# A change to a kernel

A Trainium2 kernel in Tile for eight cores. Each change is traced through the code before it is run; then its result is given, and at the end why.

## The inputs

From the reference program:

~~~python
kernel_name = 'mk_prb_d1_jaxref_r4_431418'
~~~

The reference program's inputs, by name, type and shape, before any split over the cores:

~~~text
L0_attn_hidden_states: bfloat16 [8, 512, 512]
L0_attn_w_q: bfloat16 [512, 512]
L0_attn_w_kv: bfloat16 [64, 512]
L0_attn_w_proj: bfloat16 [512, 512]
L0_attn_b_proj: bfloat16 [512]
L0_ffn_gate_w: bfloat16 [32, 512]
L0_ffn_gate_bias: bfloat16 [32]
L0_ffn_fc1_w: bfloat16 [256, 512]
L0_ffn_fc2_w: bfloat16 [512, 256]
L0_ffn_w1: bfloat16 [32, 256, 256]
L0_ffn_w2: bfloat16 [32, 256, 256]
L0_ffn_shared_up_w: bfloat16 [1024, 512]
L0_ffn_shared_down_w: bfloat16 [512, 1024]
~~~

## The kernel

This version passes the check below.

~~~python
import numpy as np
import ml_dtypes
import concourse.tile as tile
import concourse.bass as bass
from concourse import mybir
from concourse.dve_ops import TENSOR_MUL_SAT, TENSOR_TENSOR_REDUCE_ADD_MIN
from concourse.libnrt import (PhysicalAddress, get_dma_mask_from_physical,
                              logical_to_physical_core_id)
F32 = mybir.dt.float32
BF = mybir.dt.bfloat16
FP16 = mybir.dt.float16
U16 = mybir.dt.uint16
U32 = mybir.dt.uint32
I32 = mybir.dt.int32
AF = mybir.ActivationFunctionType
ALU = mybir.AluOpType
AX = mybir.AxisListType
NBF = ml_dtypes.bfloat16
def input_shard_spec():
    return {"L0_attn_hidden_states": (("core_a", "core_b", "hbm"), None, None)}
def _tables():
    d = 32
    inv = 1.0 / 10000.0 ** (np.arange(0, d, 2, dtype=np.float32) / d)
    t = np.arange(512, dtype=np.float32)
    fr = np.einsum("i,j->ij", t, inv)
    fr = np.concatenate([fr, fr], -1)
    sb = (np.arange(0, d, 2, dtype=np.float32) + 0.4 * d) / (1.4 * d)
    pw = (t - 256) / 128
    sc = sb[None, :] ** pw[:, None]
    sc = np.concatenate([sc, sc], -1)
    sgn = np.concatenate([-np.ones(16), np.ones(16)])[None, :]
    cq, sq = np.cos(fr) * sc, np.sin(fr) * sc * sgn
    ck, sk = np.cos(fr) / sc / 32, np.sin(fr) / sc / 32 * sgn
    tb = np.stack([cq, sq, ck, sk], 1)
    return np.ascontiguousarray(
        tb.reshape(4, 128, 4, 32).transpose(1, 0, 2, 3)).astype(np.float32)
def kernel(tc, ins, outs):
    nc = tc.nc
    x = ins["L0_attn_hidden_states"][0]
    W = {k[3:]: v for k, v in ins.items()}
    of = outs[0].rearrange("b s f -> (b s) f")
    E = mybir.EngineType
    p_ = np.arange(128)
    cb = np.zeros((128, 768), np.float32)
    cb[:, 0:128] = np.eye(128)
    cb[:, 128:256] = p_[:, None] < p_[None, :]
    cb[:, 640:768] = np.triu(np.full((128, 128), -1e30), 1)
    ch = np.zeros((128, 184), np.float16)
    ch[:, 0:16] = np.arange(16)
    ch[:, 16:48] = np.arange(32) - 32
    ch[:, 48:176] = (p_[:, None] % 16 == p_[None, :] % 16)
    ch[:, 176:184] = (p_[:, None] // 16 == np.arange(8)[None, :])
    tb_ = _tables().reshape(128, 512).astype(NBF)
    c16_d = nc.inline_tensor(np.concatenate([cb.astype(NBF).view(np.uint16), tb_.view(np.uint16),
                                             ch.view(np.uint16)], 1), "c16_c")
    cf = np.zeros((128, 4 + 512), np.float32)
    cf[:, 0:4] = p_[:, None] + 128 * np.arange(4)[None, :]
    cf[:, 4:] = _tables().reshape(128, 512)
    cf_d = nc.inline_tensor(cf, "cf_c")
    with tc.sbuf_pool(name="s", bufs=1) as sp, tc.psum_pool(name="pa", bufs=1) as pa:
        def T(shape, dt, name, bufs=1, tag=None):
            return sp.tile(shape, dt, name=name, bufs=bufs, tag=tag or name)
        def PS(name, shape=(128, 512), dt=F32, tag="mm", bufs=None, pool=pa):
            bufs = bufs or {"mm": 2}.get(tag, 1)
            return pool.tile(list(shape), dt, name=name, tag=tag, bufs=bufs)
        man = tc.manual_schedule(engines={E.PE, E.Activation, E.DVE, E.SP, E.Pool})
        man.__enter__()
        def tload(dst, src):
            return nc.sync.dma_start_transpose(out=dst, in_=src)
        def loadT(name, src, cols, **kw):
            t = T([128, cols // 128, src.shape[0]], BF, name, **kw)
            tload(t[:], src)
            return t
        xs = T([128, 4, 512], BF, "xs")
        for b in range(4):
            (nc.sync if b < 2 else nc.scalar).dma_start(out=xs[:, b, :], in_=x[b * 128:(b + 1) * 128, :])
        xT = loadT("xT", x, 512, tag="b4")
        gT = loadT("gT", W["ffn_gate_w"][:, :], 512)
        cct = T([128, 1464], U16, "cct")
        nc.sync.dma_start(out=cct[:], in_=c16_d[:, :])
        cbt = cct[:, 0:768].bitcast(BF)
        tabh = cct[:, 768:1280].bitcast(BF).rearrange("p (b k d) -> p b k d", b=4, k=4)
        cht = cct[:, 1280:1464].bitcast(FP16)
        idn, tri = cbt[:, 0:128], cbt[:, 128:256]
        gbias = T([128, 32], BF, "gbias")
        nc.scalar.dma_start(out=gbias[:],
                            in_=W["ffn_gate_bias"].rearrange("(o e) -> o e", o=1).broadcast_to([128, 32]))
        ones = T([128, 128], BF, "ones")
        nc.vector.memset(ones[:], 1.0)
        warm = T([128, 1], F32, "warm")
        nc.vector.memset(warm[:], 1.0)
        epst = T([128, 2], F32, "epst")
        nc.vector.memset(epst[:, 0:1], 1e-5)
        nc.vector.memset(epst[:, 1:2], 1e-30)
        nc.scalar.preload_act_table_set("natural_log_exp_and_others")
        wkvT = loadT("wkvT", W["attn_w_kv"][:, :], 512)
        cft = T([128, 516], F32, "cft")
        nc.sync.dma_start(out=cft[:], in_=cf_d[:, :])
        tab = cft[:, 4:516].rearrange("p (b k d) -> p b k d", b=4, k=4)
        wqT = loadT("wqT", W["attn_w_q"][:, :], 512)
        fc1T = loadT("fc1T", W["ffn_fc1_w"][:, :], 512)
        upT = loadT("upT", W["ffn_shared_up_w"][:, :], 512)
        w1f = W["ffn_w1"].rearrange("e i l -> (e i) l")
        w2f = W["ffn_w2"].rearrange("e l i -> (e l) i")
        w1T = [[T([128, 2, 1024], BF, f"w1T{g}{i}") for i in range(2)] for g in range(4)]
        w2T = [[T([128, 2, 1024], BF, f"w2T{g}{i}") for i in range(2)] for g in range(4)]
        downT = T([128, 8, 512], BF, "downT", 1, "upT")
        fc2T = T([128, 2, 512], BF, "fc2T", 1, "fc1T")
        bpr = T([128, 512], BF, "bpr")
        def wload():
            for g in range(4):
                for i in range(2):
                    r0 = g * 2048 + i * 1024
                    yield tload(w1T[g][i][:], w1f[r0:r0 + 1024, :])
                    yield tload(w2T[g][i][:], w2f[r0:r0 + 1024, :])
                if g == 1:
                    yield nc.sync.dma_start(out=bpr[:], in_=W["attn_b_proj"].rearrange("(o e) -> o e", o=1)
                                            .broadcast_to([128, 512]))
                    yield tload(downT[:, 0:4, :], W["ffn_shared_down_w"][:, 0:512])
                    yield tload(downT[:, 4:8, :], W["ffn_shared_down_w"][:, 512:1024])
            yield tload(projT[:], W["attn_w_proj"][:, :])
            yield tload(fc2T[:], W["ffn_fc2_w"][:, :])
        wl = wload()
        def wnext(n):
            for _ in range(n):
                next(wl, None)
        wnext(3)
        gsc = T([128, 4, 8], F32, "gsc")
        nc.gpsimd.memset(gsc[:], -1e30)
        g2 = T([128, 4, 8], F32, "g2")
        nc.gpsimd.memset(g2[:], 3e38)
        idx = T([128, 136], U16, "idx")
        nc.gpsimd.memset(idx[:, 128:136], 0)
        idw = T([128, 40], U16, "idw")
        nc.gpsimd.memset(idw[:, 32:40], 0)
        sw = T([128, 2, 4, 128], BF, "sw")
        nc.gpsimd.memset(sw[:], 0.0)
        swT = T([128, 512, 2], BF, "swT")
        cidx = T([128, 4, 40], U16, "cidx")
        nc.gpsimd.memset(cidx[:], 0)
        vaug = T([128, 4, 33], BF, "vaug")
        nc.gpsimd.memset(vaug[:, :, 32:33], 1.0)
        yg = [T([128, 516, 2], BF, f"yg{g}") for g in range(4)]
        for g in range(4):
            nc.gpsimd.memset(yg[g][:], 0.0)
        st = T([128, 4, 6], F32, "st")
        mv = T([128, 4, 2], F32, "mv")
        rs = T([128, 4], F32, "rs")
        xn = T([128, 4, 512], BF, "xn", 1, "xnon")
        xnT = T([128, 4, 512], BF, "xnT")
        for b in range(4):
            nc.vector.bn_stats(out=st[:, b, :], in_=xs[:, b, :])
            nc.vector.bn_aggr(out=mv[:, b, :], in_=st[:, b, :])
        nc.scalar.activation(rs[:], mv[:, :, 1], AF.Ln, bias=epst[:, 0:1])
        nc.scalar.activation(rs[:], rs[:], AF.Exp, scale=-0.5)
        nb = T([128, 4], F32, "nb")
        nc.vector.scalar_tensor_tensor(nb[:], mv[:, :, 0], -1.0, rs[:], op0=ALU.mult, op1=ALU.mult)
        pb1_cm = tc.psum_pool(name="pb1", bufs=1)
        pb1 = pb1_cm.__enter__()
        GA = lambda name, shape, dt=F32: PS(name, shape, dt, tag="ga", bufs=2, pool=pb1)
        pg = GA("pg", (128, 5, 32))
        for c in range(4):
            nc.tensor.matmul(pg[:, 4, :], lhsT=ones[:], rhs=gT[:, c, :], start=(c == 0), stop=False,
                             skip_group_check=True)
        for b in range(4):
            for c in range(4):
                nc.tensor.matmul(pg[:, b, :], lhsT=xT[:, c, b * 128:(b + 1) * 128], rhs=gT[:, c, :],
                                 start=False, stop=(b == 3 and c == 3), skip_group_check=True)
        bce = lambda ap: ap.unsqueeze(2).broadcast_to([128, 4, 32])
        lg = T([128, 4, 32], F32, "lg")
        gs = T([128, 32], F32, "gs")
        tmp = T([128, 4, 32], F32, "tmpg")
        sg = T([128, 4, 32], F32, "sg")
        def normv(b):
            if b < 2:
                nc.scalar.activation(xn[:, b, :], xs[:, b, :], AF.Identity, bias=nb[:, b:b + 1], scale=rs[:, b:b + 1])
            else:
                nc.vector.tensor_scalar(xn[:, b, :], xs[:, b, :], mv[:, b, 0:1], rs[:, b:b + 1],
                                        op0=ALU.subtract, op1=ALU.mult)
        def norm(b):
            if b < 2:
                normv(b)
            pt = PS(f"xt{b}", (128, 4, 128), BF, tag="q", bufs=2, pool=pb1)
            for c in range(4):
                nc.tensor.transpose(pt[:, c, :], xn[:, b, c * 128:(c + 1) * 128], idn)
            return pt
        xt = {}
        for b in (2, 3):
            normv(b)
        for b in range(2):
            xt[b] = norm(b)
        nc.vector.tensor_copy(gs[:], pg[:, 4, :])
        nc.vector.tensor_tensor(tmp[:], gs[:].unsqueeze(1).broadcast_to([128, 4, 32]), bce(mv[:, :, 0]), ALU.mult)
        nc.vector.tensor_tensor(lg[:], pg[:, 0:4, :], tmp[:], ALU.subtract)
        nc.vector.tensor_tensor(lg[:], lg[:], bce(rs[:]), ALU.mult)
        nc.scalar.activation(sg[:], lg[:], AF.Exp, scale=-1.0)
        for b in range(4):
            if b > 1:
                xt[b] = norm(b)
            nc.scalar.copy(xnT[:, :, b * 128:(b + 1) * 128], xt[b][:])
        nc.vector.tensor_scalar(sg[:], sg[:], 1.0, None, op0=ALU.add)
        nc.vector.reciprocal(sg[:], sg[:])
        sb = T([128, 4, 32], F32, "sb")
        nc.vector.tensor_tensor(sb[:], sg[:], gbias[:].unsqueeze(1).broadcast_to([128, 4, 32]), ALU.add)
        hs = T([128, 8, 512], BF, "hs")
        upp = {}
        def up(i, tag, ev=True):
            p = upp[i] = PS(f"up{i}", tag=tag, pool=pa if tag != "pp" else psp)
            for c in range(4):
                nc.tensor.matmul(p[:], lhsT=upT[:, c, i * 128:(i + 1) * 128], rhs=xnT[:, c, :],
                                 start=(c == 0), stop=(c == 3))
            if ev:
                up_out(i)
        def up_out(i):
            p = upp[i]
            if i > 5:
                nc.vector.tensor_scalar(hs[:, i, :], p[:], 0.0, None, op0=ALU.max)
            else:
                nc.scalar.activation(hs[:, i, :], p[:], AF.Relu)
        def sq(i, dve):
            if dve:
                nc.vector.tensor_tensor(hs[:, i, :], hs[:, i, :], hs[:, i, :], ALU.mult)
            else:
                nc.scalar.activation(hs[:, i, :], hs[:, i, :], AF.Square)
        pk = PS("pk", (128, 4, 64), tag="mm")
        for b in range(4):
            for c in range(4):
                nc.tensor.matmul(pk[:, b, :], lhsT=xnT[:, c, b * 128:(b + 1) * 128], rhs=wkvT[:, c, :],
                                 start=(b == 0 and c == 0), stop=(b == 3 and c == 3), skip_group_check=True)
        kf = T([128, 4, 32], F32, "kf")
        nc.scalar.copy(kf[:], pk[:, :, 0:32])
        nc.scalar.copy(vaug[:, :, 0:32], pk[:, :, 32:64])
        pq, qf = {}, {}
        def qproj(b):
            pq[b] = PS(f"pq{b}", tag="q", pool=pb1, bufs=2)
            for c in range(4):
                nc.tensor.matmul(pq[b][:], lhsT=xnT[:, c, b * 128:(b + 1) * 128], rhs=wqT[:, c, :],
                                 start=(c == 0), stop=(c == 3))
            tag = "pb" if b in (0, 3) else "pT"
            qf[b] = T([128, 16, 32], BF if b < 3 else F32, f"qf{b}", 3, tag)
            nc.scalar.copy(qf[b][:].rearrange("p h d -> p (h d)"), pq[b][:])
        qproj(0)
        t8 = T([128, 16, 8], F32, "t8")
        for i in range(16):
            nc.vector.max(t8[:, i, :], sb[:, i // 4, (i % 4) * 8:(i % 4) * 8 + 8])
        t8v = t8[:].rearrange("p (b g) k -> p b g k", b=4)
        nc.vector.tensor_tensor(gsc[:, :, 0:4], t8v[:, :, :, 0], t8v[:, :, :, 1], ALU.add)
        g8 = T([128, 4, 8], F32, "g8")
        for b in range(4):
            nc.vector.max(g8[:, b, :], gsc[:, b, :])
        nc.vector.tensor_copy(g2[:, :, 0:2], g8[:, :, 0:2])
        gm = T([128, 4, 8], F32, "gm")
        for b in range(4):
            nc.vector.match_replace(gm[:, b, :], g2[:, b, :], gsc[:, b, :], -2e30)
        sel = T([128, 4, 4], BF, "sel")
        nc.vector.tensor_scalar(sel[:], gm[:, :, 0:4], -2e30, None, op0=ALU.is_equal)
        pr = GA("pr", (128, 5, 4))
        nc.tensor.matmul(pr[:, 0:4, :], lhsT=tri, rhs=sel[:], start=True, stop=False, skip_group_check=True)
        for b in range(3):
            nc.tensor.matmul(pr[:, b + 1:4, :], lhsT=ones[:],
                             rhs=sel[:, b:b + 1, :].broadcast_to([128, 3 - b, 4]),
                             start=False, stop=False, skip_group_check=True)
        for b in range(4):
            nc.tensor.matmul(pr[:, 4, :], lhsT=ones[:], rhs=sel[:, b, :], start=False, stop=(b == 3),
                             skip_group_check=True)
        qproj(3)
        xlp = T([128, 512, 2], BF, "xlp")
        def xlat(l):
            p = PS(f"xl{l}", tag=f"y{l}")
            for c in range(4):
                nc.tensor.matmul(p[:], lhsT=fc1T[:, c, l * 128:(l + 1) * 128], rhs=xnT[:, c, :],
                                 start=(c == 0), stop=(c == 3))
            nc.scalar.copy(xlp[:, :, l], p[:])
        xlat(0)
        qkT = T([128, 4, 5, 128], BF, "qkT")
        qk = [T([128, 640], BF, f"qk{b}") for b in range(4)]
        k1 = T([128, 2, 4, 32], F32, "k1", 3, "h")
        pl = nc.gpsimd
        pl.tensor_tensor(k1[:, 0], kf[:], tab[:, :, 2, :], ALU.mult)
        pl.tensor_tensor(k1[:, 1, :, 0:16], kf[:, :, 16:32], tab[:, :, 3, 0:16], ALU.mult)
        pl.tensor_tensor(k1[:, 1, :, 16:32], kf[:, :, 0:16], tab[:, :, 3, 16:32], ALU.mult)
        for b in range(4):
            pl.tensor_tensor(qk[b][:, 512:640].rearrange("p (j d) -> p j d", j=4),
                             k1[:, 0, b:b + 1, :].broadcast_to([128, 4, 32]),
                             k1[:, 1, b:b + 1, :].broadcast_to([128, 4, 32]), ALU.add)
        def rotary_ops(b, eng):
            dt, tb = (BF, tabh) if b < 3 else (F32, tab)
            q1 = T([128, 16, 32], dt, f"q1{b}", 3, "t")
            q2 = T([128, 16, 32], dt, f"q2{b}", 3, "h")
            pv = qf[b]
            bc = lambda k, lo, hi: tb[:, b, k, lo:hi].unsqueeze(1).broadcast_to([128, 16, hi - lo])
            yield eng.tensor_tensor(q1[:], pv[:], bc(0, 0, 32), ALU.mult)
            yield eng.tensor_tensor(q2[:, :, 0:16], pv[:, :, 16:32], bc(1, 0, 16), ALU.mult)
            yield eng.tensor_tensor(q2[:, :, 16:32], pv[:, :, 0:16], bc(1, 16, 32), ALU.mult)
            yield eng.tensor_tensor(qk[b][:, 0:512].rearrange("p (h d) -> p h d", d=32), q1[:], q2[:], ALU.add)
        def rotary(b, eng):
            for _ in rotary_ops(b, eng):
                pass
        def flip(b):
            tload(qkT[:, b], qk[b][:])
        rotary(3, nc.gpsimd)
        regs, shp, py, hh = {}, {}, {}, {}
        def load_counts(*engines):
            for en in engines:
                _, regs[en] = nc.values_load_multi_w_load_instructions(
                    cnti[0:1, 0:4], engines=[en], min_val=1, max_val=512,
                    skip_runtime_bounds_check_because="counts of 512 tokens, at least 1")
        def shapes():
            for g in range(4):
                n_pe, n_act, n_dve = regs[E.PE][g], regs[E.Activation][g], regs[E.DVE][g]
                sp1, sp2 = nc.tensor.shape_register(2 * g), nc.tensor.shape_register(2 * g + 1)
                nc.tensor.move_shape([sp1, sp2], [[(1, n_pe)], [(2, n_pe)]])
                sa1, sa2, sa3 = (nc.scalar.shape_register(3 * g + i) for i in range(3))
                nc.scalar.move_shape([sa1, sa2, sa3], [[(1, n_act), (512, 2)], [(1, n_act)], [(2, n_act)]])
                sv = (nc.vector.shape_register(2 * g), nc.vector.shape_register(2 * g + 1))
                nc.vector.move_shape(list(sv), [[(1, n_dve)], [(2, n_dve)]])
                shp[g] = (sp1, sp2, sa1, sa2, sa3, sv)
        msb = T([128, 4, 32], F32, "msb")
        gneg = T([128, 4, 4], F32, "gneg")
        v = T([128, 4, 4], F32, "v")
        m8 = T([128, 4, 8], F32, "m8")
        p16 = T([128, 4, 4], F32, "p16")
        c16 = T([128, 4, 4], F32, "c16")
        mk = T([128, 4, 32], F32, "mk")
        cw = T([128, 4, 32], F32, "cw")
        ws = T([128, 4], F32, "ws")
        b16 = T([128, 16, 32], FP16, "b16", 6, "swb")
        a16 = T([128, 16, 16], FP16, "a16")
        a16r = T([128, 16, 8, 16], FP16, "a16r", 3, "pT")
        nc.vector.tensor_scalar(gneg[:], gm[:, :, 0:4], -2e30, -1e30, op0=ALU.not_equal, op1=ALU.mult)
        nc.vector.tensor_tensor(msb[:].rearrange("p b (g k) -> p b g k", g=4),
                                sb[:].rearrange("p b (g k) -> p b g k", g=4),
                                gneg[:].unsqueeze(3).broadcast_to([128, 4, 4, 8]), ALU.add)
        for b in range(4):
            nc.vector.max(m8[:, b, :], msb[:, b, :])
        nc.vector.scalar_tensor_tensor(v[:], pr[:, 0:4, :], -512.0, sel[:], op0=ALU.add, op1=ALU.mult)
        for b in range(4):
            nc.vector.match_replace(mk[:, b, :], m8[:, b, :], msb[:, b, :], -2e30)
        nc.vector.tensor_scalar(p16[:], v[:], 0.0625, -0.46875, op0=ALU.mult, op1=ALU.add)
        nc.vector.scalar_tensor_tensor(cw[:], mk[:], -2e30, sg[:], op0=ALU.is_equal, op1=ALU.mult)
        nc.vector.tensor_scalar(c16[:], p16[:], 12582912.0, -12582912.0, op0=ALU.add, op1=ALU.add)
        nc.vector.tensor_reduce(ws[:], cw[:], axis=AX.X, op=ALU.add)
        nc.vector.scalar_tensor_tensor(p16[:], c16[:], -16.0, v[:], op0=ALU.mult, op1=ALU.add)
        nc.vector.reciprocal(ws[:], ws[:])
        nc.vector.tensor_tensor(a16[:], cht[:, 0:16].unsqueeze(1).broadcast_to([128, 16, 16]),
                                p16[:].rearrange("p b g -> p (b g)").unsqueeze(2).broadcast_to([128, 16, 16]),
                                ALU.is_equal)
        nc.vector.scalar_tensor_tensor(cw[:], cw[:], 2.5, bce(ws[:]), op0=ALU.mult, op1=ALU.mult)
        nc.scalar.activation(cw[:], cw[:], AF.Ln, bias=epst[:, 1:2])
        for l in range(2):
            nc.scalar.activation(sw[:, l].rearrange("p b (g z) -> p b g z", g=4)[:, :, :, 0:4],
                                 cw[:].rearrange("p b (g a l) -> p b g a l", g=4, l=2)[:, :, :, :, l], AF.Exp, scale=0.5)
        xlat(1)
        nc.vector.tensor_tensor(a16[:].rearrange("p (b g) m -> p b (g m)", b=4),
                                a16[:].rearrange("p (b g) m -> p b (g m)", b=4),
                                cft[:, 0:4].unsqueeze(2).broadcast_to([128, 4, 64]), ALU.mult)
        nc.vector.tensor_tensor(b16[:], cht[:, 16:48].unsqueeze(1).broadcast_to([128, 16, 32]),
                                c16[:].rearrange("p b g -> p (b g)").unsqueeze(2).broadcast_to([128, 16, 32]),
                                ALU.is_equal)
        for i in (0, 8):
            nc.vector.tensor_copy(a16r[:, i:i + 8],
                                  a16[:, i:i + 8, :].unsqueeze(2).broadcast_to([128, 8, 8, 16]))
        cnti = T([128, 4], I32, "cnti")
        nc.vector.tensor_scalar(cnti[:], pr[:, 4, :], 1.0, None, op0=ALU.max)
        xpos = T([128, 4, 4, 8], FP16, "xpos")
        nc.vector.tensor_tensor(xpos[:].rearrange("p g b j -> p b g j"),
                                cht[:, 176:184].unsqueeze(1).unsqueeze(1).broadcast_to([128, 4, 4, 8]),
                                v[:].unsqueeze(3).broadcast_to([128, 4, 4, 8]), ALU.mult)
        pw = [PS(f"pw{l}", (128, 4, 128), BF, tag="mm") for l in range(2)]
        for l in range(2):
            for b in range(4):
                nc.tensor.transpose(pw[l][:, b, :], sw[:, l, b, :], idn)
            (nc.vector.tensor_copy, nc.scalar.copy)[l](swT[:, :, l], pw[l][:].rearrange("p b t -> p (b t)"))
        pi = GA("pi", (128, 128))
        for b in range(4):
            for g in range(4):
                nc.tensor.matmul(pi[:, g * 32:(g + 1) * 32],
                                 lhsT=a16r[:, b * 4 + g].rearrange("p a b -> p (a b)"),
                                 rhs=b16[:, b * 4 + g, :], start=(b == 0 and g == 0), stop=(b == 3 and g == 3),
                                 skip_group_check=True)
        qproj(1)
        qproj(2)
        r0 = rotary_ops(0, nc.vector)
        for g in range(4):
            nc.vector.tensor_copy(idw[32 * g:32 * g + 32, 0:32], pi[32 * g:32 * g + 32, g * 32:(g + 1) * 32])
        nc.vector.tensor_copy(idx[:, 0:128], pi[:])
        for _ in r0:
            pass
        flip(0)
        wnext(1)
        load_counts(E.PE, E.Activation)
        pc = GA("pc", (128, 128))
        nc.tensor.matmul(pc[:], lhsT=cht[:, 48:176], rhs=xpos[:].rearrange("p g b j -> p (g b j)"),
                         start=True, stop=True)
        up(0, "y0")
        up(1, "y1")
        nc.vector.tensor_scalar(cidx[:, :, 0:32], pc[:].rearrange("p (g c) -> p g c", g=4), 512.0, None, op0=ALU.add)
        rotary(1, nc.vector)
        flip(1)
        rotary(2, nc.vector)
        xg = T([128, 4, 516, 2], BF, "xg")
        swg = T([128, 516, 2], BF, "swg")
        nc.gpsimd.indirect_copy(out=swg[:].rearrange("p s l -> p (s l)").bitcast(F32),
                                data=swT[:].rearrange("p s l -> p (s l)").bitcast(F32),
                                idxs=idw[:, 0:33], i_know_this_is_slow=True)
        rw = [swg] + [T([128, 512, 2], BF, f"rw{a}") for a in range(1, 4)]
        for a in range(1, 4):
            nc.sync.dma_start(out=rw[a][0:128:32], in_=swg[a:128:32, 0:512, :])
        flip(2)
        flip(3)
        wnext(1)
        for g in range(4):
            nc.gpsimd.indirect_copy(out=xg[:, g].rearrange("p s l -> p (s l)").bitcast(F32),
                                    data=xlp[:].rearrange("p s l -> p (s l)").bitcast(F32),
                                    idxs=idx[:, g * 32:g * 32 + 33], i_know_this_is_slow=True)
        swb = []
        for g in range(4):
            for a in range(4):
                t = T([128, 512, 2], BF, f"swb{g}{a}", 6, "swb")
                nc.gpsimd.partition_broadcast(t[:].rearrange("p s l -> p (s l)"),
                                              rw[a][32 * g:32 * g + 1, 0:512, :].rearrange("p s l -> p (s l)"))
                swb.append(t)
        nc.gpsimd.tensor_tensor(warm[:], warm[:], warm[:], ALU.add)
        pb1_cm.__exit__(None, None, None)
        projT = T([128, 4, 512], BF, "projT", 1, "xnT")
        ps_cm = tc.psum_pool(name="pb2", bufs=1, reuse_waits="tile")
        psp = ps_cm.__enter__()
        on = T([128, 4, 512], BF, "on", 1, "xnon")
        oT = T([128, 4, 4, 128], BF, "oT", 1, "wqT")
        def bank(name, tag, shape=(128, 512), dt=F32):
            if tag == "s":
                return PS(name, shape, dt, "s", 3, psp)
            return PS(name, shape, dt, tag, pool=psp if tag == "pp" else pa)
        def scores(*units, tags=None):
            jobs = []
            for i, m in enumerate(units):
                B, j = bs[m // 4], m % 4
                nm = f"s{B.b}_{B.n}_{j}"
                B.ps[j] = bank(nm, tags[i] if tags else "y1" if B.late and j == 0 else "s")
                jobs.append([(B, j, u) for u in range(B.U)])
            for i in range(4):
                for job in jobs:
                    for B, j, u in job[i:i + 1]:
                        nk = B.nk
                        nc.tensor.matmul(B.ps[j][:, u * nk:(u + 1) * nk],
                                         lhsT=qkT[32 * j:32 * j + 32, B.b, B.n * B.U + u, :],
                                         rhs=qkT[32 * j:32 * j + 32, 0:B.b + 1, 4, :], start=True, stop=True)
        late = [0]
        class Batch:
            def __init__(self, b, n):
                self.b, self.n, self.nk = b, n, 128 * (b + 1)
                self.U = {0: 4, 1: 2, 2: 1, 3: 1}[b]
                self.late = b == 2 and n > 0
                self.ps, self.pbs, self.pTs, self.pfs = {}, {}, {}, {}
            def softmax(self, j):
                U, nk, b2 = self.U, self.nk, self.b == 2
                if not self.late and j == 0:
                    self.pb = T([128, U, 4, nk], BF, f"pb{self.b}{self.n}", 3, "pb")
                ms = []
                for u in range(U):
                    s1 = self.ps[j][:, u * nk:(u + 1) * nk]
                    nmx = T([128, 1], F32, f"nmx{self.b}{self.n}{u}{j}", 8, "nmx")
                    nc.vector.custom_op(TENSOR_TENSOR_REDUCE_ADD_MIN, out=s1, in0=s1,
                                        in1=cbt[:, 768 - nk:768], s0=3e38, s1=-1.0,
                                        accum_out=nmx[:])
                    ms.append((s1, nmx))
                    if u < U - 1 or b2:
                        yield
                if self.late:
                    pb = self.pbs[j] = T([128, 1, nk], BF, f"pb{self.b}{self.n}{j}", 3, "th"[late[0] % 2])
                    late[0] += 1
                else:
                    pb = self.pb[:, :, j, :]
                for u, (s1, nmx) in enumerate(ms):
                    nc.scalar.activation(pb[:, u, :], s1, AF.Exp, bias=nmx[:], scale=-1.0)
            def flip_pe(self, j, tag):
                p = self.pfs[j] = bank(f"fl{self.b}{self.n}{j}", tag, (128, 3, 128), BF)
                for kb in range(3):
                    nc.tensor.transpose(p[:, kb, :], self.pbs[j][:, 0, kb * 128:(kb + 1) * 128], idn)
            def flip_out(self, j, eng):
                if not self.pTs:
                    self.pT = T([128, 4, 3, 128], BF, f"pT{self.b}{self.n}", 1, f"w2T{self.n}0")
                t = self.pTs[j] = self.pT[:, j]
                eng(t, self.pfs[j][:])
            def flip(self):
                b, n, U = self.b, self.n, self.U
                self.pT = T([128, U * 4, b + 1, 128], BF, f"pT{b}{n}", 3, "pT")
                nc.sync.dma_start_transpose(out=self.pT[:].rearrange("p h k q -> p (h k) q"),
                                            in_=self.pb[:].rearrange("p u j k -> p (u j k)"))
            def av(self, w=0, heads=None, tag="pp"):
                b, n, U = self.b, self.n, self.U
                u0, u1 = 2 * w, min(2 * w + 2, U)
                nh = 4 * (u1 - u0)
                heads = range(nh) if heads is None else heads
                if heads[0] == 0:
                    self.po = bank(f"po{b}{n}{w}", tag, (128, nh, 33))
                po = self.po
                for h in heads:
                    for kb in range(b + 1):
                        nc.tensor.matmul(po[:, h, :], lhsT=self.pTs[h][:, kb, :] if self.late
                                         else self.pT[:, u0 * 4 + h, kb, :], rhs=vaug[:, kb, :],
                                         start=(h == 0 and kb == 0), stop=(h == nh - 1 and kb == b),
                                         skip_group_check=True)
            def av_out(self, w=0):
                b, n, U, po = self.b, self.n, self.U, self.po
                u0, u1 = 2 * w, min(2 * w + 2, U)
                nh = 4 * (u1 - u0)
                rc = T([128, 8], F32, f"rc{b}{n}{w}", 2, "rc")
                nc.vector.reciprocal(rc[:, 0:nh], po[:, :, 32])
                h0 = (n * U + u0) * 4
                nc.vector.tensor_tensor(
                    on[:, b, h0 * 32:(h0 + nh) * 32].rearrange("p (h d) -> p h d", d=32), po[:, :, 0:32],
                    rc[:, 0:nh].unsqueeze(2).broadcast_to([128, nh, 32]), ALU.mult)
            def out_t(self, cs, tag="pp"):
                b = self.b
                pt = self.pt = bank(f"ot{b}{self.n}", tag, (128, 4, 128), BF)
                for c in cs:
                    nc.tensor.transpose(pt[:, c, :], on[:, b, c * 128:(c + 1) * 128], idn)
            def out_c(self, cs):
                nc.scalar.copy(oT[:, self.b, cs[0]:cs[-1] + 1], self.pt[:, cs[0]:cs[-1] + 1, :])
        def ffn1(x_):
            g, e = divmod(x_, 8)
            sp1, sp2, sa1, sa2, sa3, sv = shp[g]
            o = (e % 4) * 256
            t = T([128, 2, 512], BF, f"t{x_}", 3, "t")
            h = hh[x_] = T([128, 2, 512], BF, f"h{x_}", 3, "h")
            for i in range(2):
                if i:
                    yield
                p = PS(f"u{x_}{i}")
                for l in range(2):
                    nc.tensor.matmul(p[:].shape_from_register(sp1),
                                     lhsT=w1T[g][e // 4][:, l, o + i * 128:o + i * 128 + 128],
                                     rhs=xg[:, g, 0:512, l].shape_from_register(sp2),
                                     start=(l == 0), stop=(l == 1))
                nc.vector.custom_op(TENSOR_MUL_SAT, out=t[:, i, :].shape_from_register(sv[0]),
                                    in0=p[:].shape_from_register(sv[0]),
                                    in1=swb[4 * g + e // 2][:, 0:512, e % 2].shape_from_register(sv[1]),
                                    s0=3e38, s1=0.0)
            nc.scalar.activation(h[:].shape_from_register(sa1), t[:].shape_from_register(sa1), AF.Square)
        def ffn2(x_):
            g, e = divmod(x_, 8)
            sp1, sp2, sa1, sa2, sa3, sv = shp[g]
            o = (e % 4) * 256
            if e == 0:
                py[g] = [PS(f"py{g}{l}", tag=f"y{l}") for l in range(2)]
            for l in range(2):
                for i in range(2):
                    nc.tensor.matmul(py[g][l][:].shape_from_register(sp1),
                                     lhsT=w2T[g][e // 4][:, i, o + l * 128:o + l * 128 + 128],
                                     rhs=hh[x_][:, i, :].shape_from_register(sp1),
                                     start=(e == 0 and i == 0), stop=(e == 7 and i == 1))
        def yout(g):
            sp1, sp2, sa1, sa2, sa3, sv = shp[g]
            nc.scalar.activation(yg[g][:, 0:512, 0].shape_from_register(sa3),
                                 py[g][0][:].shape_from_register(sa2), AF.Copy)
            if g < 3:
                nc.scalar.activation(yg[g][:, 0:512, 1].shape_from_register(sa3),
                                     py[g][1][:].shape_from_register(sa2), AF.Copy)
            else:
                nc.vector.tensor_copy(yg[g][:, 0:512, 1].shape_from_register(sv[1]),
                                      py[g][1][:].shape_from_register(sv[0]))
        acc = [T([128, 2, 512], F32, f"acc{i}", 1, f"w1T0{i}") for i in range(2)]
        dn = {}
        def down(b, part, parts=2):
            if part == 0:
                dn[b] = bank(f"dn{b}", "pp" if b != 2 else "y0")
            p, w = dn[b], 8 // parts
            for c in range(w * part, w * part + w):
                nc.tensor.matmul(p[:], lhsT=hs[:, c, b * 128:(b + 1) * 128], rhs=downT[:, c, :],
                                 start=(c == 0), stop=(c == 7 and b != 2))
        def down_out(b):
            nc.vector.tensor_tensor(acc[b // 2][:, b % 2, :], dn[b][:], xs[:, b, :], ALU.add)
        def bias(b):
            nc.gpsimd.tensor_tensor(acc[b // 2][:, b % 2, :], acc[b // 2][:, b % 2, :], bpr[:], ALU.add)
        yab = T([128, 2, 516, 2], BF, "yab", 1, "b4")
        ylT = T([128, 512, 2], BF, "ylT", 1, "xlp")
        def gather(g):
            nc.gpsimd.indirect_copy(out=yab[:, g % 2].rearrange("p s l -> p (s l)").bitcast(F32),
                                    data=yg[g][:].rearrange("p s l -> p (s l)").bitcast(F32),
                                    idxs=cidx[:, g, 0:33], i_know_this_is_slow=True)
        def join(g):
            a = yab[:, 0, 0:512, :] if g == 1 else ylT[:]
            (nc.vector if g > 1 else nc.gpsimd).tensor_tensor(ylT[:], a, yab[:, g % 2, 0:512, :], ALU.add)
        outp = {}
        def proj(b, cs=range(4), stop=False, tag="mm"):
            if b not in outp:
                outp[b] = bank(f"out{b}", tag)
            for c in cs:
                nc.tensor.matmul(outp[b][:], lhsT=oT[:, b, c, :], rhs=projT[:, c, :], start=(c == 0 and b != 2),
                                 stop=stop)
        tok = T([128, 1], F32, "tok")
        gath = [[T([128, 4, 512], BF, f"gath{b}{i}", 1, t) for i, t in enumerate(ts)] for b, ts in enumerate((
            ("w1T10", "w1T11"), ("w2T00", "w2T01"), ("w1T20", "w1T21"), ("w2T11", "w2T21")))]
        order = (0, 1, 3, 2)
        def fc2(b, stop=True):
            for c in range(2):
                nc.tensor.matmul(outp[b][:], lhsT=ylT[:, b * 128:(b + 1) * 128, c], rhs=fc2T[:, c, :],
                                 start=False, stop=(stop and c == 1))
        def finish(b):
            nc.vector.tensor_tensor(xs[:, b, :], outp[b][:], xs[:, b, :] if b == 2 else acc[b // 2][:, b % 2, :],
                                    ALU.add)
            nc.sync.dma_start(out=of[b * 128:(b + 1) * 128, :], in_=xs[:, b, :])
        bs = [Batch(0, 0)] + [Batch(1, n) for n in range(2)] + [Batch(2, n) for n in range(4)] + \
             [Batch(3, n) for n in range(4)]
        ALL = (0, 1, 2, 3)
        def flip_pe(m, tag):
            bs[m // 4].flip_pe(m % 4, tag)
        def flip_out(m, eng):
            bs[m // 4].flip_out(m % 4, eng)
        def ttr(m):
            sms[m] = bs[m // 4].softmax(m % 4)
            next(sms[m])
        def ex(m):
            next(sms[m], None)
        sms = {}
        def step(m, k, mid=None):
            B, j = (-1, -1) if m is None else divmod(m, 4)
            sm = iter(()) if m is None else bs[B].softmax(j)
            f1 = iter(()) if k is None else ffn1(k)
            next(sm, None)
            if mid is not None:
                mid()
            next(f1, None)
            for _ in sm:
                pass
            for _ in f1:
                pass
            if j == 3 and not bs[B].late:
                bs[B].flip()
        scores(0, 1)
        up(2, "mm", False)
        step(0, None)
        up_out(2)
        up(3, "mm")
        up(4, "y0")
        scores(2, 3)
        step(1, None)
        load_counts(E.DVE)
        shapes()
        up(5, "y1")
        up(6, "pp", False)
        up(7, "y0", False)
        step(2, None)
        step(3, None)
        up_out(6)
        up_out(7)
        scores(28, 4)
        wnext(2)
        pe_, out_ = {}, {}
        for i, k in enumerate((14, 15, 19, 20, 23, 24)):
            pe_[k] = (lambda i=i: down((0, 1, 3)[i // 2], i % 2))
            if i % 2:
                out_[k + 1] = (lambda i=i: down_out((0, 1, 3)[i // 2]))
        def plan_av(k, B, w=0):
            pe_[k] = lambda: bs[B].av(w)
            out_[k + 1] = lambda: bs[B].av_out(w)
        plan_av(4, 0, 0)
        plan_av(6, 0, 1)
        pe_[8] = lambda: bs[0].out_t(ALL)
        out_[9] = lambda: bs[0].out_c(ALL)
        plan_av(10, 7)
        plan_av(17, 1)
        plan_av(21, 8)
        plan_av(26, 9)
        for k in range(32):
            c = k // 4
            m = (28 + 2 * c, 4 + c, 29 + 2 * c, None)[k % 4]
            early = k % 8 == 1 and k > 1
            if early:
                ffn2(k - 2)
                yout(k // 8 - 1)
            step(m, k, out_.get(k))
            if k == 0:
                scores(29)
            if m is None:
                if k < 31:
                    scores(30 + 2 * c, 5 + c, 31 + 2 * c)
                else:
                    scores(12, 13, 14)
                if k in (7, 11):
                    for i in range(k - 7, k - 3):
                        sq(i, i % 2 == 1)
            if k in pe_:
                pe_[k]()
            if k > 1 and not early:
                ffn2(k - 2)
            if k % 2 == 1:
                wnext(1)
            if k == 20:
                gather(0)
                gather(1)
                join(1)
                bias(0)
            if k == 28:
                gather(2)
                bias(1)
                bias(3)
        wnext(30)
        def bias2():
            outp[2] = dn[2]
            nc.tensor.matmul(outp[2][:], lhsT=ones[0:1, :], rhs=bpr[0:1, :], start=False, stop=False)
        ffn2(30)
        step(12, None)
        step(13, None)
        join(2)
        ffn2(31)
        yout(3)
        gather(3)
        nc.gpsimd.memset(tok[:], 0.0)
        scores(15, 16)
        ttr(14)
        ttr(15)
        ex(14)
        ex(15)
        bs[3].flip()
        proj(0, (0, 1), tag="mm")
        ttr(16)
        down(2, 0, 4)
        ex(16)
        scores(17, 18, tags=("s", "pp",))
        down(2, 1, 4)
        ttr(18)
        ttr(17)
        scores(19, 20, tags=("mm", "s",))
        proj(0, (2, 3))
        ex(18)
        down(2, 2, 4)
        bs[2].av(tag="s")
        join(3)
        ex(17)
        ttr(20)
        ttr(19)
        fc2(0)
        flip_pe(16, "y1")
        ex(20)
        bs[2].av_out()
        scores(27, tags=("pp",))
        flip_out(16, nc.scalar.copy)
        flip_pe(17, "s")
        flip_pe(18, "s")
        finish(0)
        bs[10].av(tag="s")
        flip_out(17, nc.scalar.copy)
        flip_out(18, nc.vector.tensor_copy)
        bs[2].out_t(ALL, "y1")
        ex(19)
        bs[10].av_out()
        scores(21, 22, tags=("s", "mm",))
        ttr(22)
        bs[2].out_c(ALL)
        down(2, 3, 4)
        ttr(27)
        ttr(21)
        scores(23, 24, tags=("mm", "s",))
        ttr(24)
        ex(22)
        flip_pe(19, "y1")
        proj(1, (0, 1), tag="s")
        flip_out(19, nc.vector.tensor_copy)
        ex(27)
        ttr(23)
        flip_pe(20, "mm")
        proj(1, (2, 3))
        ex(21)
        fc2(1)
        ex(24)
        flip_pe(22, "pp")
        flip_pe(27, "y1")
        ex(23)
        flip_out(20, nc.vector.tensor_copy)
        finish(1)
        bs[3].av(tag="s")
        bs[10].out_t(ALL, "s")
        flip_pe(23, "mm")
        flip_out(27, nc.scalar.copy)
        bs[10].out_c(ALL)
        flip_pe(21, "s")
        bs[3].av_out()
        bs[4].av(tag="y1")
        flip_out(21, nc.scalar.copy)
        scores(25, 26, tags=("mm", "s",))
        flip_out(22, nc.vector.tensor_copy)
        proj(3, (0, 1), tag="s")
        flip_out(23, nc.scalar.copy)
        proj(3, (2, 3))
        ttr(25)
        flip_pe(24, "mm")
        ttr(26)
        ex(25)
        fc2(3)
        bs[3].out_t((0,), "mm")
        flip_out(24, nc.scalar.copy)
        bias2()
        bs[4].av_out()
        bs[5].av(tag="pp")
        fc2(2, False)
        ex(26)
        finish(3)
        bs[5].av_out()
        flip_pe(26, "y1")
        flip_pe(25, "mm")
        bs[3].out_c((0,))
        flip_out(25, nc.vector.tensor_copy)
        bs[4].out_t((1,), "s")
        flip_out(26, nc.scalar.copy)
        bs[6].av(0, (0, 1, 2), "s")
        bs[6].av(0, (3,))
        proj(2, (0,))
        bs[5].out_t((2,), "mm")
        bs[4].out_c((1,))
        proj(2, (1,))
        bs[6].av_out()
        bs[6].out_t((3,), "y1")
        bs[5].out_c((2,))
        bs[6].out_c((3,))
        proj(2, (2,))
        proj(2, (3,), True)
        finish(2)
        ps_cm.__exit__(None, None, None)
        man.__exit__(None, None, None)
        allg = [g[:] for gs_ in gath for g in gs_]
        with tc.collective(replica_groups=[list(range(8))], shared_outs=allg + [tok[:]], sems=4) as cc:
            for arm in tc.SwitchCoreId([E.Pool], n=512):
                rank = arm.logical % 8
                root = logical_to_physical_core_id(arm.logical - rank, arm.node_id_4 & 1, trn_type="TRN2")
                if rank:
                    pad = PhysicalAddress.from_phys(root, node_id=arm.node_id_4)
                    mask = get_dma_mask_from_physical(arm.pa.phys, root)
                    for b in order:
                        cc.remote_dma(gath[b][rank // 4][:, rank % 4, :], xs[:, b, :], remote_sem=cc.sems[b],
                                      pid=pad.pnc, routing_id=pad.rid, dma_engine_mask=mask)
                else:
                    tot = 0
                    cc.wait_entry_barrier(synchronizes=allg)
                    for r in range(1, 8):
                        ph = logical_to_physical_core_id(arm.logical + r, arm.node_id_4 & 1, trn_type="TRN2")
                        tot += bin(get_dma_mask_from_physical(ph, root)).count("1")
                    for b in order:
                        cc.wait_inc(cc.sems[b], tot, acquire=[g[:] for g in gath[b]])
                        for i in range(2):
                            nc.gpsimd.dma_start(out=outs[0][max(1, 4 * i):4 * i + 4, b * 128:(b + 1) * 128, :]
                                                .rearrange("r p f -> p r f"), in_=gath[b][i][:, 1 - i:4, :])
~~~

## The check

Each version is built for the chip and then run in the instruction-level simulator with its race detector on. The run must end, and the outputs must be finite and agree with the reference within bounds. A version can fail by a data race, a semaphore race, a deadlock, NaN or inf, wrong values, a read of memory that it has not written, or a refusal by the build. The simulator fills memory that was never written with NaN and refuses most reads of bytes that still belong to an earlier tile. Tile gives a tile its slot at its first write; tiles of one tag take their slots in the order in which the code first writes them, while other ready work may be reordered; a deadlock over slots is found when the kernel is built.

## Change 1, to the kernel above

~~~diff
--- before.py
+++ after.py
@@ -564,11 +564,11 @@
         dn = {}
         def down(b, part, parts=2):
             if part == 0:
-                dn[b] = bank(f"dn{b}", "pp" if b != 2 else "y0")
+                dn[b] = bank(f"dn{b}", "pp")
             p, w = dn[b], 8 // parts
             for c in range(w * part, w * part + w):
                 nc.tensor.matmul(p[:], lhsT=hs[:, c, b * 128:(b + 1) * 128], rhs=downT[:, c, :],
-                                 start=(c == 0), stop=(c == 7 and b != 2))
+                                 start=(c == 0), stop=(c == 7))
         def down_out(b):
             nc.vector.tensor_tensor(acc[b // 2][:, b % 2, :], dn[b][:], xs[:, b, :], ALU.add)
         def bias(b):
@@ -583,22 +583,26 @@
             a = yab[:, 0, 0:512, :] if g == 1 else ylT[:]
             (nc.vector if g > 1 else nc.gpsimd).tensor_tensor(ylT[:], a, yab[:, g % 2, 0:512, :], ALU.add)
         outp = {}
-        def proj(b, cs=range(4), stop=False, tag="mm"):
-            if b not in outp:
+        def proj(b, cs, tag=None, stop=False):
+            first = tag is not None
+            if first:
                 outp[b] = bank(f"out{b}", tag)
             for c in cs:
-                nc.tensor.matmul(outp[b][:], lhsT=oT[:, b, c, :], rhs=projT[:, c, :], start=(c == 0 and b != 2),
-                                 stop=stop)
+                nc.tensor.matmul(outp[b][:], lhsT=oT[:, b, c, :], rhs=projT[:, c, :], start=(first and c == cs[0]),
+                                 stop=(stop and c == cs[-1]))
         tok = T([128, 1], F32, "tok")
         gath = [[T([128, 4, 512], BF, f"gath{b}{i}", 1, t) for i, t in enumerate(ts)] for b, ts in enumerate((
             ("w1T10", "w1T11"), ("w2T00", "w2T01"), ("w1T20", "w1T21"), ("w2T11", "w2T21")))]
         order = (0, 1, 3, 2)
-        def fc2(b, stop=True):
+        def fc2(b, tag=None, stop=False):
+            first = tag is not None
+            if first:
+                outp[b] = bank(f"out{b}", tag)
             for c in range(2):
                 nc.tensor.matmul(outp[b][:], lhsT=ylT[:, b * 128:(b + 1) * 128, c], rhs=fc2T[:, c, :],
-                                 start=False, stop=(stop and c == 1))
+                                 start=(first and c == 0), stop=(stop and c == 1))
         def finish(b):
-            nc.vector.tensor_tensor(xs[:, b, :], outp[b][:], xs[:, b, :] if b == 2 else acc[b // 2][:, b % 2, :],
+            nc.vector.tensor_tensor(xs[:, b, :], outp[b][:], acc[b // 2][:, b % 2, :],
                                     ALU.add)
             nc.sync.dma_start(out=of[b * 128:(b + 1) * 128, :], in_=xs[:, b, :])
         bs = [Batch(0, 0)] + [Batch(1, n) for n in range(2)] + [Batch(2, n) for n in range(4)] + \
@@ -648,10 +652,10 @@
         scores(28, 4)
         wnext(2)
         pe_, out_ = {}, {}
-        for i, k in enumerate((14, 15, 19, 20, 23, 24)):
-            pe_[k] = (lambda i=i: down((0, 1, 3)[i // 2], i % 2))
+        for i, k in enumerate((14, 15, 19, 20, 23, 24, 28, 29)):
+            pe_[k] = (lambda i=i: down((0, 1, 3, 2)[i // 2], i % 2))
             if i % 2:
-                out_[k + 1] = (lambda i=i: down_out((0, 1, 3)[i // 2]))
+                out_[k + 1] = (lambda i=i: down_out((0, 1, 3, 2)[i // 2]))
         def plan_av(k, B, w=0):
             pe_[k] = lambda: bs[B].av(w)
             out_[k + 1] = lambda: bs[B].av_out(w)
@@ -696,10 +700,9 @@
                 gather(2)
                 bias(1)
                 bias(3)
+            if k == 30:
+                bias(2)
         wnext(30)
-        def bias2():
-            outp[2] = dn[2]
-            nc.tensor.matmul(outp[2][:], lhsT=ones[0:1, :], rhs=bpr[0:1, :], start=False, stop=False)
         ffn2(30)
         step(12, None)
         step(13, None)
@@ -708,114 +711,109 @@
         yout(3)
         gather(3)
         nc.gpsimd.memset(tok[:], 0.0)
-        scores(15, 16)
         ttr(14)
+        scores(15, 16, tags=("s", "s",))
+        scores(17, 18, tags=("y0", "y1",))
         ttr(15)
+        proj(0, (0, 1), tag="mm")
         ex(14)
+        bs[2].av(tag="s")
+        ttr(18)
         ex(15)
         bs[3].flip()
-        proj(0, (0, 1), tag="mm")
         ttr(16)
-        down(2, 0, 4)
-        ex(16)
-        scores(17, 18, tags=("s", "pp",))
-        down(2, 1, 4)
-        ttr(18)
         ttr(17)
-        scores(19, 20, tags=("mm", "s",))
         proj(0, (2, 3))
         ex(18)
-        down(2, 2, 4)
-        bs[2].av(tag="s")
         join(3)
+        ex(16)
         ex(17)
+        scores(19, 20, tags=("s", "pp",))
         ttr(20)
+        bs[10].av(tag="y1")
+        ex(20)
         ttr(19)
-        fc2(0)
-        flip_pe(16, "y1")
-        ex(20)
+        fc2(0, stop=True)
+        flip_pe(18, "s")
         bs[2].av_out()
-        scores(27, tags=("pp",))
-        flip_out(16, nc.scalar.copy)
-        flip_pe(17, "s")
-        flip_pe(18, "s")
+        flip_pe(16, "pp")
+        flip_pe(20, "mm")
         finish(0)
-        bs[10].av(tag="s")
+        bs[2].out_t(ALL, "s")
+        ex(19)
+        scores(21, 22, tags=("s", "y0",))
+        flip_out(18, nc.scalar.copy)
+        flip_out(16, nc.vector.tensor_copy)
+        bs[2].out_c(ALL)
+        scores(23, 24, tags=("mm", "s",))
+        bs[10].av_out()
+        flip_pe(17, "pp")
+        fc2(1, tag="y1")
+        ttr(21)
+        ttr(23)
+        proj(1, (0, 1))
+        flip_pe(19, "s")
+        ttr(24)
+        ex(21)
+        proj(1, (2, 3), stop=True)
+        flip_out(20, nc.vector.tensor_copy)
+        ex(23)
+        scores(27, tags=("s",))
+        ttr(22)
+        bs[10].out_t(ALL, "mm")
+        ex(24)
         flip_out(17, nc.scalar.copy)
-        flip_out(18, nc.vector.tensor_copy)
-        bs[2].out_t(ALL, "y1")
-        ex(19)
-        bs[10].av_out()
-        scores(21, 22, tags=("s", "mm",))
-        ttr(22)
-        bs[2].out_c(ALL)
-        down(2, 3, 4)
+        flip_out(19, nc.vector.tensor_copy)
+        scores(25, 26, tags=("mm", "s",))
+        ex(22)
+        bs[3].av(tag="y0")
+        bs[10].out_c(ALL)
+        finish(1)
+        flip_pe(21, "s")
+        flip_pe(24, "y1")
         ttr(27)
-        ttr(21)
-        scores(23, 24, tags=("mm", "s",))
-        ttr(24)
-        ex(22)
-        flip_pe(19, "y1")
-        proj(1, (0, 1), tag="s")
-        flip_out(19, nc.vector.tensor_copy)
         ex(27)
-        ttr(23)
-        flip_pe(20, "mm")
-        proj(1, (2, 3))
-        ex(21)
-        fc2(1)
-        ex(24)
-        flip_pe(22, "pp")
-        flip_pe(27, "y1")
-        ex(23)
-        flip_out(20, nc.vector.tensor_copy)
-        finish(1)
-        bs[3].av(tag="s")
-        bs[10].out_t(ALL, "s")
-        flip_pe(23, "mm")
+        bs[3].av_out()
+        fc2(3, tag="mm")
+        ttr(26)
+        flip_pe(23, "pp")
+        ex(26)
+        flip_out(24, nc.vector.tensor_copy)
+        proj(3, (2, 3))
+        flip_pe(22, "y0")
+        ttr(25)
+        bs[4].av(tag="s")
+        proj(3, (0, 1), stop=True)
+        ex(25)
+        flip_out(21, nc.scalar.copy)
+        flip_pe(26, "mm")
+        flip_pe(25, "s")
+        flip_out(22, nc.vector.tensor_copy)
+        bs[4].av_out()
+        flip_pe(27, "y0")
+        flip_out(23, nc.scalar.copy)
+        finish(3)
+        bs[3].out_t((0,), "pp")
+        flip_out(25, nc.vector.tensor_copy)
+        flip_out(26, nc.scalar.copy)
+        bs[5].av(tag="s")
+        bs[4].out_t((1,), "mm")
+        bs[6].av(0, (0, 1, 2), "mm")
+        bs[5].av_out()
         flip_out(27, nc.scalar.copy)
-        bs[10].out_c(ALL)
-        flip_pe(21, "s")
-        bs[3].av_out()
-        bs[4].av(tag="y1")
-        flip_out(21, nc.scalar.copy)
-        scores(25, 26, tags=("mm", "s",))
-        flip_out(22, nc.vector.tensor_copy)
-        proj(3, (0, 1), tag="s")
-        flip_out(23, nc.scalar.copy)
-        proj(3, (2, 3))
-        ttr(25)
-        flip_pe(24, "mm")
-        ttr(26)
-        ex(25)
-        fc2(3)
-        bs[3].out_t((0,), "mm")
-        flip_out(24, nc.scalar.copy)
-        bias2()
-        bs[4].av_out()
-        bs[5].av(tag="pp")
-        fc2(2, False)
-        ex(26)
-        finish(3)
-        bs[5].av_out()
-        flip_pe(26, "y1")
-        flip_pe(25, "mm")
+        bs[4].out_c((1,))
+        bs[6].av(0, (3,))
+        fc2(2, tag="y0")
+        bs[5].out_t((2,), "mm")
         bs[3].out_c((0,))
-        flip_out(25, nc.vector.tensor_copy)
-        bs[4].out_t((1,), "s")
-        flip_out(26, nc.scalar.copy)
-        bs[6].av(0, (0, 1, 2), "s")
-        bs[6].av(0, (3,))
+        bs[6].av_out()
+        bs[5].out_c((2,))
+        proj(2, (1,))
+        bs[6].out_t((3,), "mm")
         proj(2, (0,))
-        bs[5].out_t((2,), "mm")
-        bs[4].out_c((1,))
-        proj(2, (1,))
-        bs[6].av_out()
-        bs[6].out_t((3,), "y1")
-        bs[5].out_c((2,))
         bs[6].out_c((3,))
         proj(2, (2,))
-        proj(2, (3,), True)
+        proj(2, (3,), stop=True)
         finish(2)
         ps_cm.__exit__(None, None, None)
         man.__exit__(None, None, None)
~~~

### Trace

1. The diff, hunk by hunk.
 - `down`: b=2 now uses PSUM tag `pp` instead of `y0`, and its group closes at c=7.
 - `proj`, `fc2`, `finish`: a tag now opens `outp[b]` and sets `start`; `finish(2)` reads `acc[1][:, 0]`.
 - Loop plan: keys 28 and 29 of `pe_` and key 30 of `out_` are added for b=2.
 - k == 30: `bias(2)` on Pool; `bias2` is removed.
 - Tail: reordered, with new tags on `s` (3 banks), `pp` (1), `mm` (2), `y0` (1), `y1` (1).

2. Loop plan. Does a new key collide with an old one? The `plan_av` keys are 4, 6, 10, 17, 21, 26 plus `pe_[8]`; their outs are 5, 7, 9, 11, 18, 22, 27. The down outs are 16, 21, 25, 30. Nothing is overwritten. The lambda binds i by default argument, so i=6 and 7 give b=2, parts 0 and 1. `pp` was opened by `bs[9].av` at k=26 and read by `av_out` inside step 27, before `down(2, 0)` at k=28. `down_out(2)` runs as `mid` of step 30, after both halves. `hs` was squared at k=7 and 11.

3. Bias for b=2. `bias(2)` reads and writes `acc[1][:, 0]` after step 30, whose `mid` wrote it on DVE. `bpr` is loaded in `wload` and already read by `bias(0)`. The former sum was xs + down + bias + proj + fc2; the new one is the same set, since `down_out` adds `xs[:, b, :]` and `finish` adds acc. No term is dropped or doubled. GpSimd touches only SBUF here, as the Trainium skill's PSUM page demands.

4. Accumulation flags. Does each output group open once?
 - b=0: `proj(0, (0, 1), tag="mm")` starts at c=0, `proj(0, (2, 3))` continues, `fc2(0, stop=True)` closes.
 - b=1: `fc2(1, tag="y1")` starts, `proj(1, (0, 1))` and `proj(1, (2, 3), stop=True)` follow.
 - b=3: `fc2(3, tag="mm")`, then (2, 3), then (0, 1) with stop.
 - b=2: `fc2(2, tag="y0")`, then chunks 1, 0, 2, 3, the last with stop.
 The skill's PSUM page says that a first matmul clears its whole bank's bits; each group has its own bank, so no other open group loses bits.

5. Tail, banks up to `finish(0)`. The question is whether a bank is reopened before the old tile's last reader is emitted.
 - k=31 left scores 12, 13, 14 on `s`. Steps 12 and 13 consume two, so 15 and 16 take those slots.
 - 17 and 18 take `y0` and `y1`, whose `py[3]` tiles were read by `yout(3)`.
 - `out0` takes one `mm` slot.
 - `ex(14)` frees a slot for `bs[2].av(tag="s")`: `s` holds 15, 16, po2.
 - `ex(15)`, `ex(16)` free two `s` slots; `ex(18)` frees `y1`, `ex(17)` frees `y0`.
 - 19 goes to `s`; 20 goes to `pp`, free since `down_out(2)`.
 - `bs[10].av` takes `y1`. `flip_pe(18, "s")` makes `s` = po2, 19, fl18.
 - `flip_pe(16, "pp")` follows `ex(20)`; `flip_pe(20, "mm")` is the second `mm` slot beside out0.
 Every reopening follows a release.

6. Middle of the tail.
 - `bs[2].av_out` frees po2, so ot2 fits; `ex(19)` frees a slot for 21. `y0` is free for 22.
 - fl18 and ot2 leave through `flip_out(18)` and `bs[2].out_c`; 24 takes `s`, 23 takes the `mm` slot of out0 after `finish(0)`.
 - fl17 takes `pp` after `flip_out(16)`. `bs[10].av_out` frees `y1` before `fc2(1, tag="y1")`.
 - `s`: 21, 24, fl19. `ex(21)` frees one for 27: 24, fl19, 27.
 - `mm`: fl20 leaves by `flip_out(20)`, 23 by `ex(23)`; ot10 and then 25 occupy the two slots.
 - `ex(24)` and `flip_out(19)` precede 26 on `s`: 27, 26, then fl21 is the third.
 - po3 takes `y0` after `ex(22)`; fl24 takes `y1` after `finish(1)`.
 No reversal is found.

7. End of the tail.
 - `fc2(3, tag="mm")` follows `bs[10].out_c`, with 25 in the other slot.
 - fl23 on `pp` follows `flip_out(17)`; fl22 on `y0` follows `bs[3].av_out`.
 - po4 on `s` has 27 and 26 already released by `ex`; fl26 on `mm` follows `ex(25)`; fl25 on `s` sits with po4 at most after `flip_out(21)`.
 - fl27 on `y0` follows `flip_out(22)`; ot3 on `pp` follows `flip_out(23)`.
 - po5 is on `s`. ot4 and po6 take both `mm` slots after `flip_out(26)` and `finish(3)`; ot5 follows `bs[4].out_c`; ot6 follows `bs[6].av_out`.
 - `fc2(2, tag="y0")` follows `flip_out(27)`.
 As every release stands earlier in the listed order than the write that waits for it, the listed order itself is a schedule that finishes, and no slot cycle can form.

8. SBUF slots `t` and `h` (3 each), chosen by `late[0] % 2` at each late `ex`. The order 18, 16, 17, 20, 19, 21, 23, 24, 22, 27, 26, 25 gives t: 18, 17, 19, 23, 22, 26 and h: 16, 20, 21, 24, 27, 25. The fourth t (23) needs `flip_pe(18)`, the fifth (22) `flip_pe(17)`, the sixth (26) `flip_pe(19)`; all are earlier. For h, 24 needs 16, 27 needs 20, 25 needs 21: all earlier. `nmx` has 8 slots, and far fewer than eight are open between a `ttr` and its `ex`.

9. Missing producers. Each m from 14 to 27 has scores, then one `ttr`, then one `ex`, and every late m has `flip_pe` then `flip_out`. `bs[4].av` needs flips 16 to 19: done. `bs[5].av` needs 20 to 23: `flip_out(23)` is earlier. `bs[6].av(0, (0, 1, 2), "mm")` needs 24, 25, 26: done; head 3 follows `flip_out(27)` and reuses po6, as `heads[0] == 0` is false. `bs[2].av` reads pT flipped at step 11 (k=29); `bs[10]` flipped at k=30. With `bs[3].flip()` these are three live `pT` tiles; the slot taken was batch 9's, released by its av at k=26.

10. `on` and `oT`. `bs[2].out_t` follows both b=1 `av_out`s; `bs[10].out_t` follows all four for b=3. For b=2, columns 0, 1, 2, 3 come from batches 3, 4, 5, 6, each after its `av_out`. `proj(2, (1,))` follows `bs[4].out_c((1,))`; `proj(2, (0,))` follows `bs[3].out_c((0,))`; chunks 2 and 3 likewise. `fc2(0)` follows `join(3)`, which follows `gather(3)`.

11. Row tiles. The skill's PSUM page forbids different row tiles writing one bank at once. Each score tile has one bank and one j, and its bank is reused only after ScalarE or VectorE has read it, so a completed read lies between the writers.

12. Weighing. The riskiest new accesses are the single-bank uses: 17 and 18 in `y0`/`y1`, and the repeated `pp`. `yout(3)`, `ex(20)` and `down_out(2)` close them. The forecast is that the version passes; the remaining doubt lies in the length of the hand-traced reorder.

Verdict before the run: it passes the check (chance of passing: 90 in 100).

### Result

The version passed the check.

## Why change 1 passed

A near version read memory that it had not written, or went out of bounds:

~~~text
concourse.bass_interp.WorkerFailure: Worker process crashed during simulation: 1 (exit code 1), 2 (exit code 1), 3 (exit code 1), 4 (exit code 1), 5 (exit code 1), 6 (exit code 1), 7 (exit code 1), 8 (exit code 1)
Worker 1 raised RuntimeError: Attempt to read data for sbuf tensor pb20_1612 (id: 269) accessed memory that's potentially conflicting with
- pb32_1171 (line 62, id: 212)
(The other workers' errors are in this exception's `raised`, and on stderr.)
~~~

From that version to this one:

~~~diff
--- before.py
+++ after.py
@@ -712,103 +712,103 @@
         gather(3)
         nc.gpsimd.memset(tok[:], 0.0)
-        scores(17, 18, tags=("mm", "s",))
-        ttr(17)
-        scores(15, 16, tags=("mm", "y0",))
-        ex(17)
-        proj(0, (0, 1), tag="y1")
-        proj(0, (2, 3))
+        ttr(14)
+        scores(15, 16, tags=("s", "s",))
+        scores(17, 18, tags=("y0", "y1",))
         ttr(15)
+        proj(0, (0, 1), tag="mm")
+        ex(14)
+        bs[2].av(tag="s")
         ttr(18)
-        ttr(14)
-        flip_pe(17, "mm")
         ex(15)
         bs[3].flip()
+        ttr(16)
+        ttr(17)
+        proj(0, (2, 3))
+        ex(18)
+        join(3)
+        ex(16)
+        ex(17)
+        scores(19, 20, tags=("s", "pp",))
+        ttr(20)
+        bs[10].av(tag="y1")
+        ex(20)
+        ttr(19)
+        fc2(0, stop=True)
+        flip_pe(18, "s")
+        bs[2].av_out()
+        flip_pe(16, "pp")
+        flip_pe(20, "mm")
+        finish(0)
+        bs[2].out_t(ALL, "s")
+        ex(19)
+        scores(21, 22, tags=("s", "y0",))
+        flip_out(18, nc.scalar.copy)
+        flip_out(16, nc.vector.tensor_copy)
+        bs[2].out_c(ALL)
+        scores(23, 24, tags=("mm", "s",))
+        bs[10].av_out()
+        flip_pe(17, "pp")
+        fc2(1, tag="y1")
+        ttr(21)
+        ttr(23)
+        proj(1, (0, 1))
+        flip_pe(19, "s")
+        ttr(24)
+        ex(21)
+        proj(1, (2, 3), stop=True)
+        flip_out(20, nc.vector.tensor_copy)
+        ex(23)
+        scores(27, tags=("s",))
+        ttr(22)
+        bs[10].out_t(ALL, "mm")
+        ex(24)
         flip_out(17, nc.scalar.copy)
-        join(3)
-        scores(21, 22, tags=("pp", "mm",))
-        ttr(16)
-        ex(14)
-        ttr(22)
-        bs[2].av(tag="s")
-        ex(18)
-        ex(16)
-        fc2(0, stop=True)
-        ttr(21)
-        flip_pe(18, "s")
-        bs[10].av(tag="mm")
+        flip_out(19, nc.vector.tensor_copy)
+        scores(25, 26, tags=("mm", "s",))
         ex(22)
-        flip_out(18, nc.scalar.copy)
-        bs[2].av_out()
-        bs[10].av_out()
-        flip_pe(16, "s")
-        scores(19, 20, tags=("mm", "y0",))
-        bs[2].out_t(ALL, "s")
-        ttr(19)
-        fc2(1, tag="s")
-        ex(21)
-        finish(0)
-        flip_out(16, nc.scalar.copy)
-        ttr(20)
-        bs[10].out_t(ALL, "pp")
-        scores(23, 24, tags=("mm", "s",))
-        ex(19)
-        flip_pe(22, "mm")
-        bs[2].out_c(ALL)
-        flip_pe(19, "y1")
-        proj(1, (0, 1))
-        ttr(23)
-        ex(20)
-        ttr(24)
-        ex(23)
+        bs[3].av(tag="y0")
         bs[10].out_c(ALL)
-        flip_out(19, nc.vector.tensor_copy)
-        proj(1, (2, 3), stop=True)
-        flip_pe(21, "y0")
-        scores(25, 26, tags=("mm", "y1",))
-        scores(27, tags=("s",))
+        finish(1)
+        flip_pe(21, "s")
+        flip_pe(24, "y1")
+        ttr(27)
+        ex(27)
+        bs[3].av_out()
+        fc2(3, tag="mm")
+        ttr(26)
         flip_pe(23, "pp")
-        ex(24)
+        ex(26)
+        flip_out(24, nc.vector.tensor_copy)
+        proj(3, (2, 3))
+        flip_pe(22, "y0")
+        ttr(25)
+        bs[4].av(tag="s")
+        proj(3, (0, 1), stop=True)
+        ex(25)
+        flip_out(21, nc.scalar.copy)
+        flip_pe(26, "mm")
+        flip_pe(25, "s")
         flip_out(22, nc.vector.tensor_copy)
-        finish(1)
-        ttr(25)
-        flip_out(21, nc.scalar.copy)
-        ttr(27)
-        flip_pe(20, "s")
-        ex(25)
-        flip_out(20, nc.vector.tensor_copy)
-        bs[4].av(tag="mm")
-        bs[3].av(tag="s")
-        flip_pe(24, "y0")
-        ttr(26)
-        fc2(3, tag="mm")
-        ex(27)
+        bs[4].av_out()
+        flip_pe(27, "y0")
         flip_out(23, nc.scalar.copy)
-        ex(26)
-        bs[4].av_out()
-        proj(3, (2, 3))
-        flip_pe(25, "mm")
-        bs[3].av_out()
-        proj(3, (0, 1), stop=True)
+        finish(3)
+        bs[3].out_t((0,), "pp")
         flip_out(25, nc.vector.tensor_copy)
-        flip_pe(26, "s")
-        finish(3)
-        flip_out(24, nc.scalar.copy)
-        bs[3].out_t((0,), "y1")
-        flip_pe(27, "s")
-        bs[5].av(tag="y0")
-        bs[4].out_t((1,), "s")
-        flip_out(27, nc.vector.tensor_copy)
         flip_out(26, nc.scalar.copy)
+        bs[5].av(tag="s")
+        bs[4].out_t((1,), "mm")
         bs[6].av(0, (0, 1, 2), "mm")
         bs[5].av_out()
+        flip_out(27, nc.scalar.copy)
+        bs[4].out_c((1,))
+        bs[6].av(0, (3,))
+        fc2(2, tag="y0")
+        bs[5].out_t((2,), "mm")
         bs[3].out_c((0,))
-        bs[6].av(0, (3,))
-        fc2(2, tag="mm")
         bs[6].av_out()
-        bs[4].out_c((1,))
-        bs[5].out_t((2,), "y1")
+        bs[5].out_c((2,))
         proj(2, (1,))
         bs[6].out_t((3,), "mm")
-        bs[5].out_c((2,))
         proj(2, (0,))
         bs[6].out_c((3,))
~~~

Why it holds: the tail is a hand-written order, and `bs[3].flip()` reads all four j columns of `pb20`. m = 14 is batch 3, j = 2; its column is written only by the activation in `ex(14)`. Here `ex(14)` and `ex(15)` both stand before `bs[3].flip()`, after steps 12 and 13 wrote columns 0 and 1, so every byte is fresh.

The near version ran `ttr(14)`, then `ex(15)`, `bs[3].flip()`, and only later `ex(14)`. Column 2 then still held an older tile. Tag `pb` has 3 slots; the last first writes run `pb32`, `pb11`, `pb33`, `pb20`, so `pb20` follows `pb32` into its slot. The message names exactly these: a read of `pb20` met bytes of `pb32`. The message names no instruction, but in the printed code the transposing DMA of `flip` is the only reader of `pb20`, since batch 3 is not late and `flip_pe` reads only the late batches' tiles.

The deciding rule comes from the check's text and the message: most reads of bytes that still belong to an earlier tile are refused, and the near version's read of `pb20` was one of them. Tile orders a read only after writes already issued; it cannot supply one issued later. On a chip the near order would likely feed old probabilities to the transpose (not run).

PSUM reuse also holds, for example `yout(3)` before 17 and 18 take `y0` and `y1`.

The trace in hindsight. The forecast was right. Steps 5 to 8 closed the PSUM banks and the `t`/`h` slots, and their recount holds: t is 18, 17, 19, 23, 22, 26 and h is 16, 20, 21, 24, 27, 25. No step's conclusion is false; step 9 counts one `pT` tile too many as live, since in the listed order `bs[2].av` stands before `bs[3].flip()`. Step 9 came nearest to the near version's fault but left it open: it found that each m has scores, `ttr` and `ex`, and counted `pT` slots with `bs[3].flip()`, yet did not set `ex(14)` and `ex(15)` against that flip. Step 12 ranked single-bank reuse as the riskiest access, where the near run points at `pb20`. The run settles the doubt about the length of the reorder for the simulator only.

To carry over. When a hand-scheduled tail is reordered, check for each whole-tile read, such as a batch's `flip`, that every partial write of that tile is issued earlier, as well as that its slot is free.
